# A change to a kernel

A Trainium2 kernel in raw Bass. Each change is traced through the code before it is run; then its result is given, and at the end why.

## The inputs

The reference program's inputs, by name, type and shape:

~~~text
x: float32 [2048, 256]
adj: float32 [2048, 2048]
L0_gnn_weight: float32 [256, 256]
L0_gnn_bias: float32 [256]
L0_gnn_node_w: float32 [256, 1]
L0_gnn_edge_w: float32 [256, 256]
L1_gnn_W_sa: float32 [256, 256]
L1_gnn_a_sa: float32 [1, 512]
L1_gnn_W_gcnb: float32 [256, 256]
L1_gnn_b_gcnb: float32 [256]
L1_gnn_Wa: float32 [1, 512]
L1_gnn_ba: float32 [1]
L1_gnn_Wb: float32 [1, 512]
L1_gnn_bb: float32 [1]
L2_gnn_weight: float32 [256, 256]
L3_gnn_W1: float32 [256, 512]
L3_gnn_b1: float32 [512]
L3_gnn_W2: float32 [512, 512]
L3_gnn_b2: float32 [512]
L3_gnn_W3: float32 [512, 256]
L3_gnn_b3: float32 [256]
~~~

## The kernel

This version passes the check below. Parts that the changes do not touch are left out, as marked.

~~~python
from contextlib import ExitStack
import numpy as np
import concourse.bass as bass
from concourse import mybir
F32 = mybir.dt.float32
F32R = mybir.dt.float32r
BF16 = mybir.dt.bfloat16
F16 = mybir.dt.float16
ALU = mybir.AluOpType
ACT = mybir.ActivationFunctionType
AX_X = mybir.AxisListType.X
RMAX = bass.bass_isa.ReduceOp.max
RADD = bass.bass_isa.ReduceOp.add
HI, LO = 0, 1
class Chain:
    def __init__(self, eng, sem):
        self.eng, self.sem, self.base, self.n = eng, sem, 0, 0
    def link(self, ins):
        ins.then_inc(self.sem, 1)
        self.n += 1
        self.eng.wait_ge(self.sem, self.base + self.n)
# ... lines 22 to 27 left out
def wait_from(eng, sem, value):
    if not isinstance(value, int) or value > 0:
        eng.wait_ge(sem, value)
# ... lines 31 to 34 left out
def build(nc, x_in, adj_in, w0_in, b0_in, node_in, edge_in, wsa_in, asa_in, wg_in, bg_in,
          wa_in, ba_in, wb_in, bb_in, wl2_in, W1_in, b1_in, W2_in, b2_in, W3_in, b3_in, out):
    N, D = x_in.shape
    HID = W1_in.shape[1]
    P = 128
    T = N // P
    KD = D // P
    KH = HID // P
    CB = 512
    B = N // CB
    TB = CB // P
    HALF = N // 2
    BIG = 2.0 ** 53
    FAR = 1.0e38
    EPS = 1e-5
    SLOPE = 0.01
    XS = 2048.0
    TOP = 16384.0
    RE = 6
    DEEP = RE // 2
    AB = 4
    PAIRS = T // 2
    G_BANK = (6, 7, 4, 5)
    AGG_TILES = (4, 3, 3, 2, 2, 2)
    AHEAD = 3
    STORED = T - TB
    ORDER = [t for k in range(TB) for t in (STORED + k, 3 * k, 3 * k + 1, 3 * k + 2)]
    ROW_BANK = (2, 3, 0, 1)
    P0 = [(what, b, f) for what, b in (("turn", 0), ("turn", 1), ("h", 0), ("turn", 2), ("h", 1), ("turn", 3), ("h", 2),
# ... lines 64 to 71 stand in the diff
    def vec_row(v):
        return v.rearrange("(a n) -> a n", a=1).to_broadcast([P, v.shape[0]])
    ctx = ExitStack()
    with ctx:
        def sb(stack, name, shape, dt=F32):
            return stack.enter_context(nc.sbuf_tensor(name, shape, dt))
        def pair(stack, name, shape, dt=F32R):
            return [sb(stack, name + n, shape, dt) for n in ("_hi", "_lo")]
        def sem(name):
            return ctx.enter_context(nc.semaphore(name))
        before = ExitStack()
        sb(before, "first_block", [P, T, CB], BF16)
        xT0 = pair(before, "xT0", [P, KD, N])
        supf = sb(before, "supf", [P, T, D])
# ... lines 86 to 93 stand in the diff
        ones = sb(ctx, "ones", [P, T])
        epsc = sb(ctx, "epsc", [P, 1])
        mhalf = sb(ctx, "mhalf", [P, T])
        stats = sb(ctx, "stats", [P, 2, 6])
        mv = sb(ctx, "mv", [P, 2, 2])
        rstd = sb(ctx, "rstd", [P, 2, 2])
        y = sb(ctx, "y", [P, 2, D])
        xb = sb(ctx, "xb", [P, 2, D])
# ... lines 102 to 107 stand in the diff
        def in_room(first, *shape):
            flat = room[:, first:first + int(np.prod(shape))]
            return flat.rearrange("p (a b) -> p a b", a=shape[0]) if len(shape) == 2 else flat
        wsx = in_room(0, KD, D + 4)
# ... lines 112 to 123 stand in the diff
        nst = sb(lay0, "nst", [P, 5])
        pre0 = ExitStack()
        sb(pre0, "first_turned", [P, 2, T, P], F16)
        w0x = sb(pre0, "w0x", [P, KD, D + 2])
        w0s = pair(pre0, "w0s", [P, KD, D + 2])
        pre0.close()
        turned = sb(lay0, "turned", [P, 4, T, P], F16)
        mx = sb(lay0, "mx", [P, 2, 2])
        negm = sb(lay0, "negm", [P, T])
# ... lines 133 to 166 stand in the diff
        es = pair(main1, "es", [P, RE, CB])
        g4 = sb(main1, "g4", [P, TB, D])
        gate = sb(main1, "gate", [P, TB, 2])
        rz = sb(main1, "rz", [P, TB])
        z = g4
        main1.close()
        lay1.close()
# ... lines 174 to 188 left out
        wl2 = ExitStack()
        wls = pair(wl2, "wls", [P, KD, D])
        wl2.close()
        G = sb(lay23, "G", [P, T + AHEAD, HID])
        lay23.close()
        lay123.close()
# ... lines 195 to 200 stand in the diff
            slot = t if t < STORED else t + AHEAD
            return G[:, slot, :].bitcast(F16)[:, part * HID + c0:part * HID + c0 + cols]
        f16 = x16[:, :, :, :].rearrange("p a t d -> p (a t d)").rearrange("p (t c) -> p t c", t=T)
        x_landed = [sem(f"x_landed{c}") for c in range(B)]
        we_landed, we_ready = sem("we_landed"), sem("we_ready")
        w0_landed, adj_landed = sem("w0_landed"), [sem(f"adj_landed{k}") for k in range(AB)]
        bias1_landed = sem("bias1_landed")
        wt1_landed, wt2_landed = sem("wt1_landed"), sem("wt2_landed")
        wh_landed, w3_landed = sem("wh_landed"), sem("w3_landed")
        const_ready = sem("const_ready")
        w_ready = sem("w_ready")
# ... lines 212 to 215 left out
        e_mm, e_read, e_maxed = sem("e_mm"), sem("e_read"), sem("e_maxed")
        adjT_landed = [sem(f"adjT_landed{k}") for k in range(AB)]
        fill_ready, exp_done = sem("fill_ready"), sem("exp_done")
        p_hi, p_lo, sup_hi, sup_lo = sem("p_hi"), sem("p_lo"), sem("sup_hi"), sem("sup_lo")
        PT_landed = [sem(f"PT_landed{part}") for part in (HI, LO)]
        pv_mm, pv_read, xb_ready, xb_used = sem("pv_mm"), sem("pv_read"), sem("xb_ready"), sem("xb_used")
        y_normed = sem("y_normed")
# ... lines 223 to 233 stand in the diff
        g_mm, g_ev, gate_tanh, gate_ready = sem("g_mm"), sem("g_ev"), sem("gate_tanh"), sem("gate_ready")
        gated_ready, z_ready, sig_ready = sem("gated_ready"), sem("z_ready"), sem("sig_ready")
        dinv_ready, dsc_ready = sem("dinv_ready"), sem("dsc_ready")
        o2_mm, relu_ready, y2_ready = sem("o2_mm"), sem("relu_ready"), sem("y2_ready")
# ... lines 238 to 245 left out
        ctx.enter_context(nc.allow_non_contiguous_dma(reason="a few columns of weights and biases"))
        @block.sync
        def _(sp):
            x_tiles = x_in.rearrange("(t p) d -> p t d", p=P)
            for c in range(B):
                sp.dma_start(x[:, TB * c:TB * c + TB, :], x_tiles[:, TB * c:TB * c + TB, :]).then_inc(x_landed[c], 16)
                if c == 0:
                    sp.dma_start(we[:, :, :], w_tiles(edge_in)).then_inc(we_landed, 16)
# ... lines 254 to 259 stand in the diff
                    sp.wait_ge(p0_mm, P0_GROUPS)
                if t == 3 * TB:
                    sp.wait_ge(sup_lo, TB)
                sp.dma_start_transpose(adjT[:, t // TB, :, t % TB * P:(t % TB + 1) * P], adjb[:, t % AB, :]) \
                    .then_inc(adjT_landed[t % AB], 16)
            def turn_p(t, part):
                sp.wait_ge((p_hi, p_lo)[part], 2 * t + 2)
                wait_from(sp, pv_mm, t - 1)
                sp.dma_start_transpose(PT(part, t % 2), (ph, pl)[part][:, :]).then_inc(PT_landed[part], 16)
            for t in range(AB):
                turn_adj(t)
            for t in range(T):
                turn_p(t, HI)
# ... lines 273 to 289 stand in the diff
            sp.wait_ge(l1_done, 4)
            sp.dma_start(W1f[:, :, :], w_tiles(W1_in)).then_inc(wh_landed, 16)
            sp.wait_ge(w_ready, 3)
            sp.dma_start(W2f[:, :, :], w_tiles(W2_in)).then_inc(wh_landed, 16)
            sp.dma_start(b1c[:, :], b1_in.rearrange("(k p) -> p k", p=P)).then_inc(wh_landed, 16)
            sp.dma_start(b2c[:, :], b2_in.rearrange("(k p) -> p k", p=P)).then_inc(wh_landed, 16)
            sp.dma_start(brow[:, :], vec_row(b3_in)).then_inc(wh_landed, 16)
            sp.wait_ge(h1_done, 4)
            sp.dma_start(W3f[:, :, :], w_tiles(W3_in)).then_inc(w3_landed, 16)
# ... lines 299 to 305 left out
        def _(pool):
# ... lines 307 to 311 left out
            own.link(nc.gpsimd.memset(epsc[:, :], EPS))
            own.link(nc.gpsimd.memset(ones[:, :], 1.0))
            own.link(nc.gpsimd.memset(mhalf[:, :], -0.5))
            nc.gpsimd.memset(w0x[:, :, D + 1:D + 2], 0.0).then_inc(const_ready, 1)
            def norm_factor(m, u):
                pool.wait_ge(var_ready, m + 1)
                own.link(nc.gpsimd.tensor_tensor(rstd[:, u, 0:1], mv[:, u, 1:2], epsc[:, :], ALU.add))
                nc.gpsimd.tensor_tensor(rstd[:, u, 1:2], rstd[:, u, 0:1], mhalf[:, 0:1], ALU.pow) \
                    .then_inc(rstd_ready, 1)
            def bias_x(t, u, before=0):
                wait_from(pool, xb_used, before + t)
                nc.gpsimd.tensor_tensor(xb[:, u, :], tile(x, t), brow[:, :], ALU.add).then_inc(xb_ready, 1)
            def load_adj(t):
                if t >= AB:
                    pool.wait_ge(adjT_landed[t % AB], 16 * (t // AB))
                    pool.wait_ge(fill_ready, t - AB + 1)
                nc.gpsimd.dma_start(adjb[:, t % AB, :], adj_in[t * P:(t + 1) * P, :]).then_inc(adj_landed[t % AB], 16)
            for c in range(B):
                pool.wait_ge(x_landed[c], 16)
            pool.wait_ge(w0_landed, 48)
            for t in range(AB + 2):
                load_adj(t)
            pool.wait_ge(node_max, 1)
            nc.gpsimd.partition_all_reduce(nst[:, 1:2], nst[:, 0:1], P, RMAX).then_inc(node_gmax, 1)
            pool.wait_ge(tmax_ready, 1)
            nc.gpsimd.partition_all_reduce(g1[:, 1:2], g1[:, 0:1], P, RMAX).then_inc(gmax_ready, 1)
            pool.wait_ge(node_exp, 1)
            nc.gpsimd.partition_all_reduce(nst[:, 4:5], nst[:, 3:4], P, RADD).then_inc(node_sum, 1)
            for t in range(AB + 2, 2 * AB):
# ... lines 341 to 364 stand in the diff
                    norm_factor(T + b * TB + k, k % 2)
            own.leave(B)
            pool.drain().then_inc(l1_done, 1)
            pool.wait_ge(l1_done, 4)
# ... lines 369 to 373 left out
            pool.drain().then_inc(l2_done, 1)
# ... lines 375 to 401 left out
        def _(pe):
            mm = nc.tensor.matmul
            def project(to, s, cols, w, width, tiles=None):
                tiles = tiles or range(KD)
                for k in tiles:
                    for a, b in ((HI, HI), (HI, LO), (LO, HI)):
                        ins = mm(to, s[a][:, k, cols], w[b][:, k, 0:width],
                                 start=(k == 0 and (a, b) == (HI, HI)),
                                 stop=(k == tiles[-1] and a == LO))
                return ins
            pe.wait_ge(const_ready, 3)
            def group0(n):
# ... lines 414 to 416 left out
                if n < P0_SUP:
# ... lines 418 to 423 left out
                    else:
                        pe.wait_ge(we_ready, 1)
                        pe.wait_ge(p0_lo, P0.index(("turn", b, KD - 1)) + 1)
                        for k in range(KD):
                            for p, q in ((HI, HI), (HI, LO), (LO, HI)):
                                ins = mm(bank(to), wes[p][:, k, f * P:(f + 1) * P], xT0[q][:, k, b * CB:(b + 1) * CB],
                                         start=(k == 0 and (p, q) == (HI, HI)), stop=(k == KD - 1 and p == LO))
                else:
                    t = n - P0_SUP
                    pe.wait_ge(w_ready, 1)
                    ins = project(bank(to, D + 2), xT0, slice(t * P, (t + 1) * P), w0s, D + 2)
                ins.then_inc(p0_mm, 1)
            def scores(t):
                if t == 0:
                    pe.wait_ge(p0_lo, P0_SUP)
                for c in range(B):
                    if c % 2 == 0:
                        wait_from(pe, e_read, 2 * (t - 1) + c // 2 + 1)
                    for k in range(KD):
                        for p, q in ((HI, HI), (HI, LO), (LO, HI)):
                            ins = mm(bank(c), hT[p][:, k, t * P:(t + 1) * P], hT[q][:, k, c * CB:(c + 1) * CB],
# ... lines 445 to 447 left out
            def weighted(t):
                u = t % 2
                wait_from(pe, pv_read, t - 1)
                for part in (HI, LO):
                    pe.wait_ge(PT_landed[part], 16 * (t + 1))
                for jt in range(T):
                    ins = mm(bank(6 + u), PT(HI, u)[:, jt, :], sup[:, jt, :], start=(jt == 0), stop=False,
                             skip_group_check=True)
                    ins = mm(bank(6 + u, D), PT(LO, u)[:, jt, :], sup[:, jt, 0:D], start=False, stop=(jt == T - 1),
                             skip_group_check=True)
                ins.then_inc(pv_mm, 1)
# ... lines 459 to 463 left out
            scores(1)
            pe.wait_ge(p0_lo, P0_GROUPS)
            for t in range(2, T):
                scores(t)
# ... lines 468 to 502 stand in the diff
                        wait_from(pe, agg_lo, (layer * B + b) * KD + f - 1)
                    if f == 0 and isinstance(b, int) and b == 0:
                        pe.wait_ge(conv_lo, layer * T + jt + 1)
                    for part in (HI, LO):
                        ins = mm(bank(4 + f), x16[:, part, jt, f * P:(f + 1) * P],
                                 adj(b, jt), start=(jt == 0 and part == HI),
                                 stop=(jt == T - 1 and part == LO))
                    if diag and jt == 0:
                        if isinstance(b, int) and b == 0:
                            pe.wait_ge(conv_lo, layer * T + TB)
# ... lines 513 to 521 left out
            def attend(b, pair):
                pe.wait_ge(es_lo, b * PAIRS + pair + 1)
                for jt in (2 * pair, 2 * pair + 1):
                    for k in range(TB):
                        if jt == 0 and b:
                            pe.wait_ge(z_ready, (b - 1) * TB + k + 1)
                        for p, q in ((HI, HI), (HI, LO), (LO, HI)):
                            ins = mm(bank(k, D + 2), es[p][:, (b * T + jt) % RE, k * P:(k + 1) * P], H[q][:, jt, :],
                                     start=(jt == 0 and (p, q) == (HI, HI)), stop=(jt == T - 1 and p == LO))
                ins.then_inc(e_used, 1)
            def neighbours(b):
                pe.wait_ge(agg_lo, (b + 1) * KD)
# ... lines 534 to 551 stand in the diff
                block1(b)
            pe.drain().then_inc(l1_done, 1)
            def out2(b):
                pe.wait_ge(w_ready, 3)
                for k in range(TB):
# ... lines 557 to 559 left out
                    project(bank(k, D), agg, slice(k * P, (k + 1) * P), wls, D).then_inc(o2_mm, 1)
# ... lines 561 to 569 left out
            def hidden1(b):
                pe.wait_ge(agg_lo, (2 * B + b + 1) * KD)
                for o in range(KH):
                    pe.wait_ge(h_f, 2 + b * KH + o - 1)
                    for k in range(KD):
                        for p, q in ((HI, HI), (HI, LO), (LO, HI)):
                            ins = mm(bank(o % 2), W1s[p][:, k, o * P:(o + 1) * P], agg[q][:, k, :],
                                     start=(k == 0 and (p, q) == (HI, HI)), stop=(k == KD - 1 and p == LO))
                    ins.then_inc(h_mm, 1)
            def rows(b, ws, width, last=False, uncounted=0):
                for k in range(TB):
# ... lines 581 to 585 left out
                    to = ROW_BANK[k] if last else 2 + k % 2
                    for o in range(KH):
                        if k == 0:
                            pe.wait_ge(h_lo, 2 + b * KH + o + 1)
                        for p, q in ((HI, HI), (HI, LO), (LO, HI)):
                            ins = mm(bank(to, width), hh[p][:, o, k * P:(k + 1) * P], ws[q][:, o, :],
# ... lines 592 to 649 left out
        def _(act):
# ... lines 651 to 662 left out
            def make_fill(t):
# ... lines 664 to 666 left out
                run(fill[:, t % 2, :], adjb[:, t % AB, :], ACT.Copy, scale=BIG, bias=-BIG,
                    accum_out=deg[:, t:t + 1]).then_inc(fill_ready, 1)
# ... lines 669 to 672 left out
            def p_high(t):
                wait_from(act, PT_landed[HI], 16 * t)
                act.wait_ge(exp_done, t + 1)
                for h in range(2):
                    cols = slice(h * HALF, (h + 1) * HALF)
# ... lines 678 to 693 left out
            for c in range(TB):
                part0 = slice(c * T // TB, (c + 1) * T // TB)
                run(sup[:, part0, 0:D], supf[:, part0, :], ACT.Copy, scale=g1[:, 2:3]).then_inc(sup_hi, 1)
# ... lines 697 to 699 left out
            make_fill(3)
            for t in range(2, T):
                exp_row(t)
# ... lines 703 to 724 stand in the diff
            def edge_exp(b, pair):
                n, s = b * PAIRS + pair, slice(2 * (b * PAIRS + pair) % RE, 2 * (b * PAIRS + pair) % RE + 2)
                act.wait_ge(tm_ready, 2 * (n + 1))
                wait_from(act, e_used, n + 1 - DEEP)
                own.link(run(es[HI][:, s, :], tm[:, s, :], ACT.Exp, scale=SLOPE - 1.0))
                run(tm[:, s, :], tm[:, s, :], ACT.Exp, scale=SLOPE - 1.0).then_inc(ef_ready, 1)
            def gates(b):
                act.wait_ge(g_ev, (b + 1) * TB)
                run(gate[:, :, :], gate[:, :, :], ACT.Tanh, scale=0.5).then_inc(gate_tanh, 1)
# ... lines 734 to 743 left out
            def block1(b):
# ... lines 745 to 752 left out
                if b < B - 1:
                    edge_exp(b + 1, 0)
                gated(b)
# ... lines 756 to 764 stand in the diff
                if t >= T - TB:
                    act.wait_ge(y_normed, layer * T + t + 1)
                run(x16[:, HI, t, :], x[:, t, :], ACT.Copy, scale=scale).then_inc(conv_hi, 1)
            act.wait_ge(agg_mm, B * KD)
            act.wait_ge(dsc_ready, 1)
# ... lines 770 to 773 left out
            act.drain().then_inc(l1_done, 1)
# ... lines 775 to 849 left out
        def _(dve):
# ... lines 851 to 854 left out
            def split(full, parts):
                own.link(nc.vector.tensor_copy(parts[HI][:, :, :], full))
                own.link(tt(parts[LO][:, :, :], full, parts[HI][:, :, :].bitcast(F32), ALU.subtract))
            def low(to, frm, high):
                return tt(to, frm, high.bitcast(F32), ALU.subtract)
            def normed(m, u, to):
                dve.wait_ge(rstd_ready, m + 1)
                ts(to, y[:, u, :], mv[:, u, 0:1], rstd[:, u, 1:2], ALU.subtract, ALU.mult).then_inc(y_normed, 1)
# ... lines 863 to 871 left out
            for n, (what, b, f) in enumerate(P0):
# ... lines 873 to 878 left out
                parts, cols = (xT0 if what == "turn" else hT), slice(b * CB, (b + 1) * CB)
# ... lines 880 to 884 left out
            def masked_max(t, u, h):
# ... lines 886 to 888 left out
                cols = slice(h * HALF, (h + 1) * HALF)
                nc.vector.tensor_tensor_reduce(out=em[:, u, cols], in0=banks, in1=fill[:, t % 2, cols], scale=1.0,
                                               scalar=-3.0e38, op0=ALU.add, op1=ALU.max,
                                               accum_out=mx[:, u, h:h + 1]).then_inc(e_read, 1)
            def p_low(t, u):
                wait_from(dve, PT_landed[LO], 16 * t)
                for h in range(2):
                    dve.wait_ge(p_hi, 2 * t + h + 1)
                    cols = slice(h * HALF, (h + 1) * HALF)
                    stt(pl[:, cols], em[:, u, cols], TOP, ph[:, cols], ALU.mult, ALU.subtract).then_inc(p_lo, 1)
            def final0(t, u):
                dve.wait_ge(exp_done, t + 1)
                own.link(ts(rowf[:, u, 0:1], negm[:, t:t + 1], BIG / 2, nl[:, t:t + 1], ALU.is_lt, ALU.mult))
                own.link(nc.vector.reciprocal(rowf[:, u, 1:2], Z[:, t:t + 1]))
                own.link(tt(rowf[:, u, 2:3], rowf[:, u, 0:1], rowf[:, u, 1:2], ALU.mult))
                dve.wait_ge(pv_mm, t + 1)
                dve.wait_ge(xb_ready, t + 1)
                stt(y[:, u, :], bank(6 + u, D), rowf[:, u, 2:3], xb[:, u, :], ALU.mult, ALU.add).then_inc(xb_used, 1)
                dve.wait_ge(xb_used, t + 1)
                stt(y[:, u, :], ps[:, 6 + u, D:2 * D], rowf[:, u, 2:3], y[:, u, :], ALU.mult, ALU.add) \
                    .then_inc(pv_read, 1)
                dve.wait_ge(pv_read, t + 1)
                moments(u)
            def maxima(t, u):
                dve.wait_ge(fill_ready, t + 1)
                masked_max(t, u, 0)
# ... lines 915 to 928 stand in the diff
                dve.wait_ge(p0_hi, n + 1)
                own.link(nc.vector.tensor_copy(nl[:, t:t + 1], ps[:, 4 + n % 4, D:D + 1]))
                nc.vector.tensor_reduce(smax[:, t:t + 1], bank(4 + n % 4, D), AX_X, ALU.max,
                                        apply_absolute_value=True).then_inc(p0_lo, 1)
            nc.vector.reduce_max(nst[:, 0:1], nl[:, :], AX_X).then_inc(node_max, 1)
            dve.wait_ge(p0_lo, P0_GROUPS)
            nc.vector.reduce_max(g1[:, 0:1], smax[:, :], AX_X).then_inc(tmax_ready, 1)
            p_low(0, 0)
            dve.wait_ge(node_gmax, 1)
            ts(nst[:, 2:3], nst[:, 1:2], -1.0, None, ALU.mult).then_inc(node_neg, 1)
            scale_of(1)
            maxima(1, 1)
            for c in range(TB):
                part0 = slice(c * T // TB, (c + 1) * T // TB)
                dve.wait_ge(sup_hi, c + 1)
                stt(sup[:, part0, D:2 * D], supf[:, part0, :], g1[:, 2:3], sup[:, part0, 0:D], ALU.mult, ALU.subtract) \
                    .then_inc(sup_lo, 1)
            p_low(1, 1)
            dve.wait_ge(node_sum, 1)
            own.link(nc.vector.reciprocal(nst[:, 3:4], nst[:, 4:5]))
            own.link(ts(nst[:, 3:4], nst[:, 3:4], g1[:, 3:4], 1.0 / TOP, ALU.mult, ALU.mult))
# ... lines 950 to 1001 stand in the diff
                    ALU.mult, ALU.subtract).then_inc(agg_lo, 1)
            def edge_scores(b, pair):
                j0 = 2 * pair
                own.link(ts(nb[:, :, :], adjT[:, bass.ds(b, 1), j0:j0 + 2, :].rearrange("p a j c -> p (a j) c"), -1.0, -FAR, ALU.add, ALU.mult))
                wait_from(dve, es_lo, b * PAIRS + pair + 1 - DEEP)
                for jt in (j0, j0 + 1):
                    stt(tm[:, (b * T + jt) % RE, :], slrow[:, b * CB:(b + 1) * CB], ex[:, jt, 0:1], nb[:, jt % 2, :],
                        ALU.add, ALU.max).then_inc(tm_ready, 1)
# ... lines 1010 to 1015 left out
            def neighbours(b):
                for k in range(TB):
# ... lines 1018 to 1021 left out
                    tt(gate[:, k, :], ps[:, G_BANK[k], D:D + 2], tile(ex, n)[:, 2:4], ALU.add).then_inc(g_ev, 1)
            def make_gates(b):
                dve.wait_ge(gate_tanh, b + 1)
                ts(gate[:, :, :], gate[:, :, :], 0.5, 0.5, ALU.mult, ALU.add).then_inc(gate_ready, 1)
            def joined(b):
                dve.wait_ge(e_used, (b + 1) * PAIRS)
                own.link(tt(rz[:, :], ps[:, 0:TB, D:D + 1].rearrange("p a b -> p (a b)"),
# ... lines 1029 to 1035 stand in the diff
                    stt(z[:, k, :], bank(k, D), rz[:, k:k + 1], g4[:, k, :], ALU.mult, ALU.add) \
                        .then_inc(z_ready, 1)
                dve.wait_ge(z_ready, (b + 1) * TB)
            def residual(b, k):
                n = b * TB + k
                dve.wait_ge(sig_ready, n + 1)
                own.link(tt(y[:, k % 2, :], y[:, k % 2, :], tile(x, n), ALU.add))
# ... lines 1043 to 1071 left out
                    edge_scores(b + 1, 2)
            def conv_low(layer, t, scale):
                dve.wait_ge(conv_hi, layer * T + t + 1)
                stt(x16[:, LO, t, :], x[:, t, :], scale, x16[:, HI, t, :], ALU.mult, ALU.subtract) \
# ... lines 1076 to 1086 stand in the diff
                conv_low(1, 4 + 2 * k, dsc[:, 4 + 2 * k:5 + 2 * k])
                conv_low(1, 5 + 2 * k, dsc[:, 5 + 2 * k:6 + 2 * k])
                residual(B - 1, k)
            for t in range(T - TB, T):
                conv_low(1, t, dsc[:, t:t + 1])
            dve.drain().then_inc(l1_done, 1)
            dve.wait_ge(l1_done, 4)
# ... lines 1094 to 1125 left out
            def weight_bound(i, w):
                nc.vector.tensor_reduce(wm[:, i, 0:1], w.rearrange("p a b -> p (a b)"), AX_X, ALU.max,
                                        apply_absolute_value=True).then_inc(wmax_ready, 1)
# ... lines 1129 to 1210 left out
~~~

## The check

Each version is built for the chip and then run in the instruction-level simulator with its race detector on. The run must end, and the outputs must be finite and agree with the reference within bounds. A version can fail by a data race, a semaphore race, a deadlock, NaN or inf, wrong values, a read of memory that it has not written, or a refusal by the build. The simulator fills memory that was never written with NaN and refuses most reads of bytes that still belong to an earlier tile.

## Change 1, to the kernel above

~~~diff
--- before.py
+++ after.py
@@ -64,8 +64,8 @@
                                        ("h", 3)) for f in range(KD)]
     P0_SUP = len(P0)
     P0_GROUPS = P0_SUP + T
-    P1_SPLITS = KD * B + T
-    P1_GROUPS = P1_SPLITS + B
+    TURNS, GROUP, KEPT = T // 2, 4 * KD * P, 3
+    AGG_FIRST = (8, 2, 2, 2, 1, 1)
     assert HID == CB and N == 2 * 8 * P
     def w_tiles(w):
         return w.rearrange("(k p) n -> p k n", p=P)
@@ -86,8 +86,12 @@
         before.close()
         adjT = sb(ctx, "adjT", [P, B, T, CB], BF16)
         x = sb(ctx, "x", [P, T, D])
+        before = ExitStack()
+        adjb = sb(before, "adjb", [P, AB, N], BF16)
+        before.close()
+        x16 = sb(ctx, "x16", [P, 2, T, D], F16)
         ident = sb(ctx, "ident", [P, P])
-        identb = sb(ctx, "identb", [P, P], BF16)
+        identb = sb(ctx, "identb", [P, P], F16)
         deg = sb(ctx, "deg", [P, T])
         dinv = sb(ctx, "dinv", [P, T])
         dsc = sb(ctx, "dsc", [P, T])
@@ -102,6 +106,10 @@
         brow = sb(ctx, "brow", [P, D])
         gm = sb(ctx, "gm", [P, T])
         g1 = sb(ctx, "g1", [P, 4])
+        gw = sb(ctx, "gw", [P, 5])
+        ex = sb(ctx, "ex", [P, T, 4])
+        vj = sb(ctx, "vj", [P, T, 1])
+        bab = sb(ctx, "bab", [P, 1, 2])
         wm = sb(ctx, "wm", [P, 2, 2])
         adjf = sb(ctx, "adjf", [P, 2, HALF])
         room = adjf[:, :, :].rearrange("p a b -> p (a b)")
@@ -112,12 +120,15 @@
         wgx = in_room(KD * (D + 4), KD, D + 2)
         arow = in_room(KD * (2 * D + 6), 2 * D)
         scr = in_room(KD * (2 * D + 6) + 2 * D, D)
+        w16 = in_room(KD * (2 * D + 6), KD * (D + 4)).bitcast(F16).rearrange("p (a k n) -> p a k n", a=2, k=KD)
         wlf = in_room(0, KD, D)
         W2f = in_room(0, KH, HID)
         W3f = in_room(0, KH, D)
         ob = in_room(KH * D, 2, D)
         lay0 = ExitStack()
+        fill = sb(lay0, "fill", [P, 2, N], BF16)
         hT = pair(lay0, "hT", [P, KD, N])
+        sb(lay0, "rest_of_H", [P, 4 * T])
         sup = sb(lay0, "sup", [P, T, 2 * D], F16)
         smax = sb(lay0, "smax", [P, T])
         nl = sb(lay0, "nl", [P, T])
@@ -133,34 +144,26 @@
         Z = sb(lay0, "Z", [P, T])
         rowf = sb(lay0, "rowf", [P, 2, 3])
         em = sb(lay0, "em", [P, 2, N])
-        fill = sb(lay0, "fill", [P, 2, N], BF16)
         pre0 = ExitStack()
         we = sb(pre0, "we", [P, KD, D])
         wes = pair(pre0, "wes", [P, KD, D])
         pre0.close()
         main0 = ExitStack()
         ph, pl = (sb(main0, name, [P, N], F16) for name in ("ph", "pl"))
-        adjb = sb(main0, "adjb", [P, AB, N], BF16)
         main0.close()
         lay0.close()
         def PT(part, u):
             return turned[:, 2 * u + part, :, :]
         lay123 = ExitStack()
-        x16 = sb(lay123, "x16", [P, 2, T, D], F16)
+        pre1 = ExitStack()
+        xT16 = sb(pre1, "xT16", [P, KEPT, GROUP], F16)
+        pre1.close()
         agg = pair(lay123, "agg", [P, KD, CB])
         lay1 = ExitStack()
         H = pair(lay1, "H", [P, T, D + 2])
         slrow = sb(lay1, "slrow", [P, N])
-        ex = sb(lay1, "ex", [P, T, 4])
-        vj = sb(lay1, "vj", [P, T, 1])
         wi = sb(lay1, "wi", [P, T])
-        bab = sb(lay1, "bab", [P, 1, 2])
         wgs = pair(lay1, "wgs", [P, KD, D + 2])
-        pre1 = ExitStack()
-        wss = pair(pre1, "wss", [P, KD, D + 4])
-        wlb = pair(pre1, "wlb", [P, KD, P])
-        xT1 = pair(pre1, "xT1", [P, KD, N])
-        pre1.close()
         main1 = ExitStack()
         nb = sb(main1, "nb", [P, 2, CB], BF16)
         tm = sb(main1, "tm", [P, RE, CB])
@@ -195,6 +198,11 @@
         ps = ctx.enter_context(nc.psum_tensor("ps", [P, 8, CB], F32))
         def bank(n, cols=CB):
             return ps[:, n, 0:cols]
+        def bank16(n):
+            return ps[:, n, :].bitcast(F16)
+        def turned16(t, part, k):
+            q = (t % 2 * 2 + part) * KD + k
+            return xT16[:, t // 2 % KEPT, q * P:(q + 1) * P]
         def adj(b, jt):
             return adjT[:, bass.ds(b, 1), jt, :].rearrange("p a c -> p (a c)")
         def g16(t, part, c0=0, cols=HID):
@@ -223,11 +231,12 @@
         var_ready, rstd_ready = sem("var_ready"), sem("rstd_ready")
         turns = sem("turns")
         act_own, dve_own, pool_own = sem("act_own"), sem("dve_own"), sem("pool_own")
-        l0_done, l1_done, l2_done = sem("l0_done"), sem("l1_done"), sem("l2_done")
+        l1_done, l2_done = sem("l1_done"), sem("l2_done")
         h1_done, h2_done = sem("h1_done"), sem("h2_done")
         conv_hi, conv_lo = sem("conv_hi"), sem("conv_lo")
         agg_mm, agg_hi, agg_lo = sem("agg_mm"), sem("agg_hi"), sem("agg_lo")
-        wlb_ready = sem("wlb_ready")
+        wsmax_ready, wsmax_all, w16_ready = sem("wsmax_ready"), sem("wsmax_all"), sem("w16_ready")
+        t16_mm, t16_read, sl_mm, sl_read = sem("t16_mm"), sem("t16_read"), sem("sl_mm"), sem("sl_read")
         p1_mm, p1_hi, p1_lo, ex_ready = sem("p1_mm"), sem("p1_hi"), sem("p1_lo"), sem("ex_ready")
         w_exp, H_ready = sem("w_exp"), sem("H_ready")
         tm_ready, ef_ready, es_lo, e_used = sem("tm_ready"), sem("ef_ready"), sem("es_lo"), sem("e_used")
@@ -254,6 +263,14 @@
             sp.dma_start(w0x[:, :, 0:D], w_tiles(w0_in)).then_inc(w0_landed, 16)
             sp.dma_start(w0x[:, :, D:D + 1], w_tiles(node_in)).then_inc(w0_landed, 16)
             sp.dma_start(brow[:, :], vec_row(b0_in)).then_inc(w0_landed, 16)
+            sp.dma_start(wsx[:, :, 0:D], w_tiles(wsa_in)).then_inc(wt1_landed, 16)
+            sp.dma_start(arow, asa_in.to_broadcast([P, 2 * D])).then_inc(wt1_landed, 16)
+            sp.dma_start(wgx[:, :, 0:D], w_tiles(wg_in)).then_inc(wt1_landed, 16)
+            for g, (w, b) in enumerate(((wa_in, ba_in), (wb_in, bb_in))):
+                cols = w.rearrange("a (s k p) -> p s k a", s=2, p=P)
+                sp.dma_start(wgx[:, :, D + g:D + g + 1], cols[:, 0, :, :]).then_inc(wt1_landed, 16)
+                sp.dma_start(wsx[:, :, D + 2 + g:D + 3 + g], cols[:, 1, :, :]).then_inc(wt1_landed, 16)
+                sp.dma_start(bab[:, 0, g:g + 1], vec_row(b)).then_inc(bias1_landed, 16)
             def turn_adj(t):
                 sp.wait_ge(adj_landed[t % AB], 16 * (t // AB + 1))
                 if t == TB:
@@ -273,17 +290,7 @@
                 turn_p(t, LO)
                 if t + AB < T:
                     turn_adj(t + AB)
-            sp.wait_ge(sup_lo, TB)
-            sp.dma_start(wsx[:, :, 0:D], w_tiles(wsa_in)).then_inc(wt1_landed, 16)
-            sp.dma_start(arow, asa_in.to_broadcast([P, 2 * D])).then_inc(wt1_landed, 16)
-            sp.dma_start(wgx[:, :, 0:D], w_tiles(wg_in)).then_inc(wt1_landed, 16)
-            for g, (w, b) in enumerate(((wa_in, ba_in), (wb_in, bb_in))):
-                cols = w.rearrange("a (s k p) -> p s k a", s=2, p=P)
-                sp.dma_start(wgx[:, :, D + g:D + g + 1], cols[:, 0, :, :]).then_inc(wt1_landed, 16)
-                sp.dma_start(wsx[:, :, D + 2 + g:D + 3 + g], cols[:, 1, :, :]).then_inc(wt1_landed, 16)
-            sp.wait_ge(l0_done, 4)
-            for g, b in enumerate((ba_in, bb_in)):
-                sp.dma_start(bab[:, 0, g:g + 1], vec_row(b)).then_inc(bias1_landed, 16)
+            sp.wait_ge(xb_ready, T)
             sp.dma_start(brow[:, :], vec_row(bg_in)).then_inc(bias1_landed, 16)
             sp.wait_ge(H_ready, 2)
             sp.dma_start(wlf[:, :, :], w_tiles(wl2_in)).then_inc(wt2_landed, 16)
@@ -341,24 +348,33 @@
                 load_adj(t)
             bias_x(0, 0)
             bias_x(1, 1)
-            for t in range(T - 2):
+            def conv_high(t):
+                if t == 0:
+                    pool.wait_ge(fill_ready, T)
+                    for k in range(AB):
+                        pool.wait_ge(adjT_landed[k], 16 * (T // AB))
+                pool.wait_ge(y_normed, t + 1)
+                nc.gpsimd.tensor_scalar(x16[:, HI, t, :], x[:, t, :], XS, None, ALU.mult).then_inc(conv_hi, 1)
+            for t in range(T):
                 norm_factor(t, t % 2)
-                bias_x(t + 2, t % 2)
+                if t + 2 < T:
+                    bias_x(t + 2, t % 2)
                 if t + 2 * AB < T:
                     load_adj(t + 2 * AB)
-            norm_factor(T - 2, 0)
-            norm_factor(T - 1, 1)
-            pool.drain().then_inc(l0_done, 1)
-            pool.wait_ge(l0_done, 4)
+                if t == 2:
+                    pool.wait_ge(wsmax_ready, 1)
+                    nc.gpsimd.partition_all_reduce(gw[:, 1:2], gw[:, 0:1], P, RMAX).then_inc(wsmax_all, 1)
+                if t == T - 5:
+                    for c in range(7):
+                        conv_high(c)
+                if t == T - 4:
+                    for c in range(7, 12):
+                        conv_high(c)
+                if t >= T - 3:
+                    conv_high(t - 1)
+            conv_high(T - 1)
             own.link(nc.gpsimd.tensor_scalar(dinv[:, :], deg[:, :], 1.0 / BIG, N + 1.0, ALU.mult, ALU.add))
             nc.gpsimd.tensor_tensor(dinv[:, :], dinv[:, :], mhalf[:, :], ALU.pow).then_inc(dinv_ready, 1)
-            for t in range(T):
-                nc.gpsimd.tensor_scalar(x16[:, HI, t, :], x[:, t, :], XS, None, ALU.mult).then_inc(conv_hi, 1)
-            pool.wait_ge(w_ready, 2)
-            for part in (HI, LO):
-                nc.gpsimd.tensor_copy(wlb[part][:, :, :],
-                                      wss[part][:, :, D + 1:D + 2].bitcast(F32).to_broadcast([P, KD, P])) \
-                    .then_inc(wlb_ready, 1)
             with pool.Fori(0, B) as b:
                 own.enter(b, TB)
                 for k in range(TB):
@@ -468,35 +484,52 @@
                 if t == 2:
                     pe.wait_ge(sup_lo, TB)
                 weighted(t - 2)
+            def turn16(g):
+                pe.wait_ge(conv_lo, 2 * g + 2)
+                if g >= 2:
+                    pe.wait_ge(t16_read, g - 1)
+                for i in range(2):
+                    for part in (HI, LO):
+                        for k in range(KD):
+                            q = (2 * i + part) * KD + k
+                            ins = nc.tensor.transpose(bank16(4 + g % 2)[:, q * P:(q + 1) * P],
+                                                      x16[:, part, 2 * g + i, k * P:(k + 1) * P], identb[:, :])
+                ins.then_inc(t16_mm, 1)
+            def project16(t):
+                if t == 0:
+                    pe.wait_ge(w16_ready, 1)
+                    pe.wait_ge(e_read, 2 * T)
+                if t >= 4:
+                    pe.wait_ge(p1_hi, t - 3)
+                    pe.wait_ge(p1_lo, t - 3)
+                pe.wait_ge(t16_read, t // 2 + 1)
+                for k in range(KD):
+                    for p, q in ((HI, HI), (HI, LO), (LO, HI)):
+                        ins = mm(bank(t % 4, D + 4), turned16(t, p, k), w16[:, q, k, :],
+                                 start=(k == 0 and (p, q) == (HI, HI)), stop=(k == KD - 1 and p == LO))
+                ins.then_inc(p1_mm, 1)
+            def left_row(b):
+                if b == 0:
+                    pe.wait_ge(p1_lo, T)
+                    pe.wait_ge(pv_read, T)
+                if b >= 2:
+                    pe.wait_ge(sl_read, b - 1)
+                for k in range(TB):
+                    ins = nc.tensor.transpose(ps[:, 6 + b % 2, k * P:(k + 1) * P],
+                                              ex[:, b * TB + k, 1:2].to_broadcast([P, P]), ident[:, :])
+                ins.then_inc(sl_mm, 1)
             weighted(T - 2)
-            weighted(T - 1)
-            pe.drain().then_inc(l0_done, 1)
-            pe.wait_ge(l0_done, 4)
-            for n in range(P1_GROUPS):
-                if n >= 4:
-                    pe.wait_ge(p1_hi, n - 3)
-                    pe.wait_ge(p1_lo, min(n - 3, P1_SPLITS))
-                to = n % 4
-                if n < 2 * B:
-                    b, f = n // KD, n % KD
-                    for k in range(TB):
-                        ins = nc.tensor.transpose(ps[:, to, k * P:(k + 1) * P],
-                                                  x[:, b * TB + k, f * P:(f + 1) * P], ident[:, :])
-                elif n < P1_SPLITS:
-                    t = n - 2 * B
-                    if t == 0:
-                        pe.wait_ge(w_ready, 2)
-                        pe.wait_ge(p1_lo, 2 * B)
-                    ins = project(bank(to, D + 4), xT1, slice(t * P, (t + 1) * P), wss, D + 4)
-                else:
-                    b = n - P1_SPLITS
-                    if b == 0:
-                        pe.wait_ge(wlb_ready, 2)
-                    for k in range(KD):
-                        for p, q in ((HI, HI), (HI, LO), (LO, HI)):
-                            ins = mm(bank(to), wlb[p][:, k, :], xT1[q][:, k, b * CB:(b + 1) * CB],
-                                     start=(k == 0 and (p, q) == (HI, HI)), stop=(k == KD - 1 and p == LO))
-                ins.then_inc(p1_mm, 1)
+            turn16(0)
+            for g in range(1, TURNS):
+                if g == 3:
+                    weighted(T - 1)
+                turn16(g)
+                project16(2 * g - 2)
+                project16(2 * g - 1)
+            project16(T - 2)
+            project16(T - 1)
+            left_row(0)
+            left_row(1)
             def aggregate_tiles(layer, b, f, jts, diag=False):
                 for jt in jts:
                     if jt == 0:
@@ -534,18 +567,24 @@
                 for k in range(TB):
                     project(bank(G_BANK[k], D + 2), agg, slice(k * P, (k + 1) * P), wgs, D + 2).then_inc(g_mm, 1)
             def block1(b):
-                first = 0
+                first, tiles = 0, AGG_TILES if b else AGG_FIRST
                 wait_from(pe, g_ev, b * TB)
                 for pair in range(PAIRS):
-                    if pair < len(AGG_TILES):
-                        for jt in range(first, first + AGG_TILES[pair]):
+                    if pair < len(tiles):
+                        for jt in range(first, first + tiles[pair]):
                             for f in range(KD):
                                 aggregate_tiles(0, b, f, (jt,))
-                        first += AGG_TILES[pair]
+                            if b == 0 and jt == 3:
+                                left_row(2)
+                                left_row(3)
+                        first += tiles[pair]
+                    if b == 0 and pair == 0:
+                        pe.wait_ge(H_ready, 2)
                     attend(b, pair)
-                    if pair == len(AGG_TILES) - 1:
+                    if pair == len(tiles) - 1:
+                        if b == 0:
+                            pe.wait_ge(sl_read, B)
                         neighbours(b)
-            pe.wait_ge(H_ready, 2)
             for k in range(AB):
                 pe.wait_ge(adjT_landed[k], 16 * (T // AB))
             for b in range(B):
@@ -703,22 +742,29 @@
                 p_high(t)
                 if t + 2 < T:
                     make_fill(t + 2)
-            act.drain().then_inc(l0_done, 1)
-            act.wait_ge(l0_done, 4)
-            for n in range(P1_GROUPS):
-                act.wait_ge(p1_mm, n + 1)
-                b, f, t = n // KD, n % KD, n - 2 * B
-                if n < 2 * B:
-                    run(xT1[HI][:, f, b * CB:(b + 1) * CB], bank(n % 4), ACT.Copy).then_inc(p1_hi, 1)
-                elif n < P1_SPLITS:
-                    own.link(run(vj[:, t, :], ps[:, n % 4, D:D + 1], ACT.Exp, scale=-SLOPE))
-                    run(H[HI][:, t, 0:D], bank(n % 4, D), ACT.Copy, scale=vj[:, t, :]).then_inc(p1_hi, 1)
-                else:
-                    b = n - P1_SPLITS
-                    run(slrow[:, b * CB:(b + 1) * CB], bank(n % 4), ACT.Copy).then_inc(p1_hi, 1)
+            def turned_read(g):
+                act.wait_ge(t16_mm, g + 1)
+                act.wait_ge(e_read, 2 * T)
+                if g >= KEPT:
+                    act.wait_ge(p1_mm, 2 * (g - KEPT) + 2)
+                run(xT16[:, g % KEPT, :], bank16(4 + g % 2), ACT.Copy).then_inc(t16_read, 1)
+            def projected(t):
+                act.wait_ge(p1_mm, t + 1)
+                own.link(run(vj[:, t, :], ps[:, t % 4, D:D + 1], ACT.Exp, scale=gw[:, 4:5]))
+                run(H[HI][:, t, 0:D], bank(t % 4, D), ACT.Copy, scale=vj[:, t, :]).then_inc(p1_hi, 1)
+            def left_row(b):
+                act.wait_ge(sl_mm, b + 1)
+                run(slrow[:, b * CB:(b + 1) * CB], bank(6 + b % 2), ACT.Copy).then_inc(sl_read, 1)
+            turned_read(0)
+            for g in range(1, TURNS):
+                turned_read(g)
+                projected(2 * g - 2)
+                projected(2 * g - 1)
+            projected(T - 2)
+            projected(T - 1)
             run(H[HI][:, :, D:D + 1], vj[:, :, :], ACT.Copy).then_inc(H_ready, 1)
-            act.wait_ge(ex_ready, 1)
-            run(wi[:, :], ex[:, :, 1], ACT.Exp, scale=SLOPE).then_inc(w_exp, 1)
+            left_row(0)
+            left_row(1)
             def agg_high(layer, b, f):
                 act.wait_ge(agg_mm, (layer * B + b) * KD + f + 1)
                 run(agg[HI][:, f, :], bank(4 + f), ACT.Copy, scale=1.0 / XS).then_inc(agg_hi, 1)
@@ -756,9 +802,13 @@
                 if b < B - 1:
                     edge_exp(b + 1, 1)
                     edge_exp(b + 1, 2)
-            act.wait_ge(p1_lo, P1_SPLITS)
-            for pair in range(DEEP):
-                edge_exp(0, pair)
+            edge_exp(0, 0)
+            left_row(2)
+            left_row(3)
+            edge_exp(0, 1)
+            act.wait_ge(ex_ready, 1)
+            run(wi[:, :], ex[:, :, 1], ACT.Exp, scale=SLOPE).then_inc(w_exp, 1)
+            edge_exp(0, 2)
             for b in range(B):
                 block1(b)
             def conv_high(layer, t, scale):
@@ -915,14 +965,44 @@
                 masked_max(t, u, 1)
                 dve.wait_ge(e_read, 2 * t + 2)
                 ts(negm[:, t:t + 1], mx[:, u, 0:1], mx[:, u, 1:2], -1.0, ALU.max, ALU.mult).then_inc(e_maxed, 1)
+            def weight_products():
+                dve.wait_ge(wt1_landed, 7 * 16)
+                for k in range(KD):
+                    for g, c in ((0, D), (1, 0)):
+                        own.link(nc.vector.tensor_tensor_reduce(
+                            out=scr, in0=wsx[:, k, 0:D], in1=arow[:, c:c + D], scale=1.0, scalar=0.0,
+                            op0=ALU.mult, op1=ALU.add, accum_out=wsx[:, k, D + g:D + g + 1]))
+                nc.vector.tensor_reduce(gw[:, 0:1], wsx.rearrange("p a b -> p (a b)"), AX_X, ALU.max,
+                                        apply_absolute_value=True).then_inc(wsmax_ready, 1)
+            def weight_parts():
+                dve.wait_ge(wsmax_all, 1)
+                own.link(ts(gw[:, 3:4], gw[:, 1:2], 1e-30, 1.0 / TOP, ALU.max, ALU.mult))
+                own.link(nc.vector.reciprocal(gw[:, 2:3], gw[:, 3:4]))
+                own.link(ts(gw[:, 3:4], gw[:, 3:4], 1.0 / XS, None, ALU.mult))
+                own.link(ts(gw[:, 4:5], gw[:, 3:4], -SLOPE, None, ALU.mult))
+                own.link(ts(w16[:, HI, :, :], wsx, gw[:, 2:3], None, ALU.mult))
+                stt(w16[:, LO, :, :], wsx, gw[:, 2:3], w16[:, HI, :, :], ALU.mult, ALU.subtract) \
+                    .then_inc(w16_ready, 1)
+            def conv_first(tiles):
+                for t in tiles:
+                    dve.wait_ge(conv_hi, t + 1)
+                    stt(x16[:, LO, t, :], x[:, t, :], XS, x16[:, HI, t, :], ALU.mult, ALU.subtract) \
+                        .then_inc(conv_lo, 1)
+            def projected(t):
+                dve.wait_ge(p1_hi, t + 1)
+                own.link(ts(ex[:, t, :], ps[:, t % 4, D:D + 4], gw[:, 3:4], None, ALU.mult))
+                stt(H[LO][:, t, 0:D], bank(t % 4, D), vj[:, t, :], H[HI][:, t, 0:D].bitcast(F32),
+                    ALU.mult, ALU.subtract).then_inc(p1_lo, 1)
             def round0(t):
                 u = t % 2
                 maxima(t, u)
-                if t >= 5:
-                    normed(t - 5, 1 - u, x[:, t - 5, :])
                 if t >= 3:
                     final0(t - 3, 1 - u)
+                if t == T - 1:
+                    conv_first(range(3))
                 p_low(t, u)
+                if t >= 3:
+                    normed(t - 3, 1 - u, x[:, t - 3, :])
             maxima(0, 0)
             for t in range(T):
                 n = P0_SUP + t
@@ -950,52 +1030,42 @@
             own.link(ts(nl[:, :], nl[:, :], nst[:, 3:4], None, ALU.mult))
             for t in range(2, T):
                 round0(t)
-            normed(T - 5, 1, x[:, T - 5, :])
+                if t == 4:
+                    weight_products()
+                if t == 6:
+                    weight_parts()
+            conv_first(range(3, 10))
             final0(T - 3, 1)
-            normed(T - 4, 0, x[:, T - 4, :])
-            final0(T - 2, 0)
+            conv_first(range(10, 12))
             normed(T - 3, 1, x[:, T - 3, :])
-            dve.wait_ge(wt1_landed, 7 * 16)
-            for k in range(KD):
-                for g, c in ((0, D), (1, 0)):
-                    own.link(nc.vector.tensor_tensor_reduce(
-                        out=scr, in0=wsx[:, k, 0:D], in1=arow[:, c:c + D], scale=1.0, scalar=0.0,
-                        op0=ALU.mult, op1=ALU.add, accum_out=wsx[:, k, D + g:D + g + 1]))
-            final0(T - 1, 1)
-            normed(T - 2, 0, x[:, T - 2, :])
-            normed(T - 1, 1, x[:, T - 1, :])
-            dve.drain().then_inc(l0_done, 1)
-            dve.wait_ge(l0_done, 4)
-            for n in range(2 * B):
-                b, f = n // KD, n % KD
-                cols = slice(b * CB, (b + 1) * CB)
-                dve.wait_ge(p1_hi, n + 1)
-                low(xT1[LO][:, f, cols], bank(n % 4), xT1[HI][:, f, cols]).then_inc(p1_lo, 1)
-            own.link(nc.vector.tensor_copy(wss[HI][:, :, :], wsx))
-            low(wss[LO][:, :, :], wsx, wss[HI][:, :, :]).then_inc(w_ready, 1)
-            for n in range(2 * B, P1_SPLITS):
-                t = n - 2 * B
-                dve.wait_ge(p1_hi, n + 1)
-                own.link(nc.vector.tensor_copy(ex[:, t, :], ps[:, n % 4, D:D + 4]))
-                stt(H[LO][:, t, 0:D], bank(n % 4, D), vj[:, t, :], H[HI][:, t, 0:D].bitcast(F32),
-                    ALU.mult, ALU.subtract).then_inc(p1_lo, 1)
-                dve.wait_ge(conv_hi, t + 1)
-                stt(x16[:, LO, t, :], x[:, t, :], XS, x16[:, HI, t, :], ALU.mult, ALU.subtract) \
-                    .then_inc(conv_lo, 1)
-            split(wgx, wgs)
-            dve.wait_ge(bias1_landed, 48)
-            own.link(tt(ex[:, :, 2:4], ex[:, :, 2:4], bab[:, :, :].to_broadcast([P, T, 2]), ALU.add))
-            dve.sem_inc(ex_ready, 1)
+            conv_first(range(12, 13))
             for part in (HI, LO):
                 own.link(nc.vector.memset(H[part][:, :, D + 1:D + 2].bitcast(F32), 0.0))
+            final0(T - 2, 0)
+            conv_first(range(13, 14))
+            normed(T - 2, 0, x[:, T - 2, :])
+            for t in range(4):
+                projected(t)
+            final0(T - 1, 1)
+            conv_first(range(T - 2, T - 1))
+            normed(T - 1, 1, x[:, T - 1, :])
+            for t in range(4, 6):
+                projected(t)
+            conv_first(range(T - 1, T))
+            for t in range(6, T):
+                projected(t)
             dve.wait_ge(H_ready, 1)
             low(H[LO][:, :, D:D + 1], vj[:, :, :], H[HI][:, :, D:D + 1]).then_inc(H_ready, 1)
-            dve.wait_ge(dinv_ready, 1)
-            ts(dsc[:, :], dinv[:, :], XS, None, ALU.mult).then_inc(dsc_ready, 1)
-            dve.wait_ge(w_exp, 1)
-            own.link(ts(wi[:, :], wi[:, :], EPS, None, ALU.mult))
-            dve.wait_ge(p1_mm, P1_GROUPS)
-            dve.wait_ge(p1_hi, P1_GROUPS)
+            def gate_parts():
+                split(wgx, wgs)
+                dve.sem_inc(w_ready, 1)
+                dve.wait_ge(bias1_landed, 48)
+                own.link(tt(ex[:, :, 2:4], ex[:, :, 2:4], bab[:, :, :].to_broadcast([P, T, 2]), ALU.add))
+                dve.sem_inc(ex_ready, 1)
+                dve.wait_ge(dinv_ready, 1)
+                ts(dsc[:, :], dinv[:, :], XS, None, ALU.mult).then_inc(dsc_ready, 1)
+                dve.wait_ge(w_exp, 1)
+                own.link(ts(wi[:, :], wi[:, :], EPS, None, ALU.mult))
             def agg_low(layer, b, f):
                 dve.wait_ge(agg_hi, (layer * B + b) * KD + f + 1)
                 stt(agg[LO][:, f, :], bank(4 + f), 1.0 / XS, agg[HI][:, f, :].bitcast(F32),
@@ -1029,7 +1099,7 @@
                             wi[:, bass.ds(b * TB, TB)], ALU.add))
                 own.link(nc.vector.reciprocal(rz[:, :], rz[:, :]))
                 dve.wait_ge(gate_ready, b + 1)
-                own.link(tt(rz[:, :], rz[:, :], gate[:, :, 0], ALU.mult))
+                own.link(stt(rz[:, :], rz[:, :], gw[:, 3:4], gate[:, :, 0], ALU.mult, ALU.mult))
                 for k in range(TB):
                     n = b * TB + k
                     dve.wait_ge(gated_ready, n + 1)
@@ -1076,11 +1146,14 @@
                     .then_inc(conv_lo, 1)
             for k in range(AB):
                 dve.wait_ge(adjT_landed[k], 16 * (T // AB))
+            dve.wait_ge(sl_read, 1)
             edge_scores(0, 0)
             edge_scores(0, 1)
             edge_low(0, 0)
             edge_low(0, 1)
             edge_scores(0, 2)
+            gate_parts()
+            dve.wait_ge(sl_read, B)
             for b in range(B):
                 block1(b)
             for k in range(TB):
~~~

### Trace

1. Hunks in diff order.
   - Constants: TURNS=8, GROUP=1024, KEPT=3, AGG_FIRST.
   - `adjb` moves under `x16` (both now in ctx); `identb` becomes F16; `gw`, `ex`, `vj`, `bab` go to ctx; `w16` is laid over `arow` and `scr`.
   - lay0: `fill` goes first, `rest_of_H` pads; `xT16` replaces `wss`, `wlb`, `xT1`.
   - `bank16` and `turned16` helpers; semaphores `wsmax_*`, `w16_ready`, `t16_*`, `sl_*`; `l0_done` goes.
   - SP: weight loads early, `brow` after `xb_ready` 16.
   - Pool: `conv_high` is spread over the tile loop, an all-reduce at t=2.
   - PE: `turn16`, `project16`, `left_row`, a new `block1`.
   - ACT: `turned_read`, `projected`, `left_row`, edge order.
   - DVE: `weight_products`, `weight_parts`, `conv_first`, `projected`, `gate_parts`, earlier `normed`, and `gw` in `joined`.

2. Sizes: N=2048, T=16, TB=4, AB=4, B=4. The strides of the passing code (`wgx` of D+2 columns, `ps[:, 6 + u, D:2 * D]` in one 512-column bank) go with D=256, KD=2. `adjb` is 4·2048·2 = 16384 B, `x16` 2·16·256·2 = 16384 B, an exact overlay. Does `x16` get written while `adjb` is still read? Pool's `conv_high(0)` waits `fill_ready` 16 and every `adjT_landed[k]` at 64, so both readers are done; DVE's low part follows `conv_hi`. Closed.

3. lay0 against lay123: `fill` 8192 B lies under `xT16` (6144) and `agg` (8192). `hT` 32768 plus `rest_of_H` 256 equals the `H` pair 33024. `turned_read` waits `e_read` 32, after the last read of `fill` and `hT`. DVE's `H` memset follows round0(15), whose `masked_max` needs the last scores. `slrow` overlays `sup`; `left_row(0)` on PE waits `pv_read` 16 and ACT's write follows `sl_mm`. These orders hold.

4. Room: `wsx` at 0..520, `wgx` 520..1036, `arow` 1036..1548, `scr` 1548..1804, `w16` 1036..1556. `weight_parts` writes `w16` after `wsmax_all`, which follows every read of `arow`. `gw[:, 4:5]` reaches ACT through `w16_ready` and `p1_mm`. Values: x·2048 with |x| at most about 16 stays below 32768, weights at most 16384, both inside f16. The scale removed from `H` comes back through `gw[:, 3:4]` in `joined`. Any earlier use of `adjf` would be in left-out lines; nothing printed conflicts.

5. Transposes: 8 of 128 f16 columns fill one bank of 2 KiB, each with unit step and even length. The Trainium skill's PSUM page says a transpose of 2-byte elements writes pairs into one 4-byte word, right when the pairs are aligned. Here they are. Slot and q indices of `turn16` and `turned16` agree.

6. Pool at t=2: `norm_factor(2)` and `bias_x(4)` first, then the wait on `wsmax_ready`. `bias_x(4)` needs `xb_used` 4, from final0(3) in round0(6). `weight_products` ran after round0(4), so `wsmax_ready` is already 1. round0(6)'s `normed(3)` needs `rstd_ready` 4, from `norm_factor(3)` just after the reduce. No cycle here.

7. General pace: `bias_x(t, u)` runs `wait_from(pool, xb_used, before + t)`, so tile m needs `xb_used` ≥ m. `final0(m)` increments it once, as its own `dve.wait_ge(xb_used, t + 1)` confirms. Thus bias_x(m) passes only after the first stt of final0(m-1). In round0(t), `normed(t-3)` follows final0(t-3), so `norm_factor(t-3)` is reachable.

8. Can Pool supply `conv_hi` when DVE asks? Pool at t=11 (T-5): `norm_factor(11)` needs `var_ready` 12 (final0(11), round0(14)); `bias_x(13)` needs `xb_used` 13, from final0(12) in round0(15). Then `for c in range(7)` issues conv_high(0..6), raising `conv_hi` to 7. DVE in round0(15) runs final0(12) before `conv_first(range(3))`, which needs only 3. That part goes through.

9. DVE after round0(15): `conv_first(range(3, 10))` comes before `final0(T - 3, 1)`. Its trips t=3..6 wait `conv_hi` 4..7, which are met. Trip t=7 waits `conv_hi` ≥ 8. The eighth increment is conv_high(7), in Pool's branch `if t == T - 4: for c in range(7, 12)`.

10. Does Pool get there? At t=12 its order is `norm_factor(12)` (`var_ready` 13, from final0(12), met), then, since 14 < 16, `bias_x(14, 0)`, with `wait_ge(xb_used, 14)`. `xb_used` stands at 13, from final0(0) to final0(12). The fourteenth increment is in final0(13), which DVE issues only after `conv_first(range(3, 10))`. DVE waits there for `conv_hi` 8, which Pool issues only after `bias_x(14)`. Each stands behind the other on its own queue.

11. Could another increment break the cycle? ACT's `conv_high` increments `conv_hi` only late in layer 1. The printed increment of `xb_used` is only that in `final0`, and its exact wait t+1 rules out a second source in layer 0. The `load_adj` branch at t=12 is skipped (20 < 16 is false). Waiting counts are constants, so timing cannot alter this.

12. Remaining places: ACT's edge_exp(0,0), left_row(2), left_row(3) against PE's `block1(0)` after jt=3 and DVE's `sl_read` 1 run in a consistent order; AGG_FIRST sums to 16; `neighbours` waits `sl_read` 4 before reusing banks 6 and 7, and `wgs` is split before any agg_low.

13. Weighing: overlays, banks and scaling close. The cycle of steps 9 and 10 is met on every schedule, before any output of layer 1: DVE at `conv_hi` ≥ 8, Pool at `xb_used` ≥ 14. No earlier race appears in the printed lines. The forecast is a deadlock.

Verdict before the run: it deadlocks (chance of passing: 4 in 100).

### Result

The version deadlocked.

~~~text
DeadlockException: Deadlock detected!
simulate(): machine quiescent with 23 timeline(s) still parked — deadlock:
  core 0 I-1841: parked on SemWait { wait: SyncWait { sync_type: semaphore, id: 144, ant_name: Some("pv_read"), wait_mode: sem_ge_imm, wait_value: Some(14), wait_reg: None }, receive_overhead_ns: 12 }
  core 0 I-196: parked on SemWait { wait: SyncWait { sync_type: semaphore, id: 145, ant_name: Some("xb_ready"), wait_mode: sem_ge_imm, wait_value: Some(16), wait_reg: None }, receive_overhead_ns: 0 }
  core 0 I-412: parked on SemWait { wait: SyncWait { sync_type: semaphore, id: 146, ant_name: Some("xb_used"), wait_mode: sem_ge_imm, wait_value: Some(14), wait_reg: None }, receive_overhead_ns: 35 }
[cut]
~~~

## Trying a fix

Steps 9 and 10 found this cycle: I-412 is Pool's `bias_x(14)` at `xb_used` 14; PE at `pv_read` 14 and SP at `xb_ready` 16 follow. The same slip recurs: `conv_first(range(12, 13))` needs `conv_hi` 13, behind `bias_x(15)` at `xb_used` 15. Moving `bias_x` last mends both.

~~~diff
--- before.py
+++ after.py
@@ -358,6 +358,4 @@
             for t in range(T):
                 norm_factor(t, t % 2)
-                if t + 2 < T:
-                    bias_x(t + 2, t % 2)
                 if t + 2 * AB < T:
                     load_adj(t + 2 * AB)
@@ -373,4 +371,6 @@
                 if t >= T - 3:
                     conv_high(t - 1)
+                if t + 2 < T:
+                    bias_x(t + 2, t % 2)
             conv_high(T - 1)
             own.link(nc.gpsimd.tensor_scalar(dinv[:, :], deg[:, :], 1.0 / BIG, N + 1.0, ALU.mult, ALU.add))
~~~

At t=12 Pool raises `conv_hi` to 12 on `y_normed` 12 alone, and at t=13 to 13 on `y_normed` 13, each before its `bias_x`. Then `final0(13)` and `final0(14)` free `xb_used`. Counts stay equal. The new risk is `load_adj` and the t=2 reduce ahead of `bias_x`; their producers need only earlier bias tiles. A race or wrong value in the late part, hidden until now, is the larger risk. Chance of passing: 77 in 100.

The patched version passed the check.

The pass confirms that no wait cycle is left in the simulator; the patched version was not run on a chip. It cures the fault. Given up is the early issue of `bias_x`, which now also stands behind `load_adj` and the t=2 reduce; only the conversions from t=12 on had to pass it. The forecast's "on `y_normed` 12 alone" is false: `norm_factor(12)` before them still waits for `var_ready` 13.

## Why change 1 failed

The code decides this case: when two in-order queues each wait for an increment that stands behind the other's wait, no timing frees them. The printed part of the message shows Pool's side, `xb_used` 14; DVE's wait for `conv_hi` 8 stands in no printed line of it and follows from the code.

In the passing kernel the same `bias_x` wait was harmless: Pool's `conv_hi` increments came after `l0_done`, and DVE asked for none before it. The wait is also one tile stricter than the slot needs. Tile t uses slot t % 2, last read by final0(t-2), which raises `xb_used` to t-1.

A chip would hang too (not run): the counts are constants, and the Trainium skill's PSUM page calls the VectorE and GpSimdE queues strict FIFO.

The trace in hindsight. The forecast was right, and steps 9 and 10 decided it. Step 11 holds too: `load_adj` is skipped since 20 < 16 is false.

The trace stopped at the first cycle. The later one, between `conv_first(range(12, 13))` and `bias_x(15)`, would have held DVE and Pool again had only the conversions of t=12 been moved.

Step 1 is loose in one detail: it puts `adjb` in ctx, while the code enters it on `before`, which is closed before `x16` is made, and that is what lays the two over each other.

Step 4 left any earlier use of `adjf` to unprinted lines, and steps 6 to 8 and 10 take `var_ready` from `moments`, whose body is left out. The deadlock settled neither the overlays nor the scaling of steps 2 to 5; the patched version, which keeps them, passed the check.

To carry over. When work fed by another engine is moved ahead of a step whose increment that engine still waits for, list both queues in order with the counts, and go on past the first cycle to the later trips. For a double-buffer wait, also count what the last reader of its own slot supplies: tile t in two slots needs t-1 releases.
